# A change to a kernel

A Trainium2 kernel in raw Bass. Each change is traced through the code before it is run; then its result is given, and at the end why.

## The inputs

From the reference program:

~~~python
kernel_name = 'mk_seq_postln_d1_jaxref_r4_309a5f'
~~~

The reference program's inputs, by name, type and shape:

~~~text
L0_attn_x: float32 [8, 512, 256]
L0_attn_in_proj_w: float32 [512, 256]
L0_attn_in_proj_b: float32 [512]
L0_attn_conv_w: float32 [256, 1, 4]
L0_attn_conv_b: float32 [256]
L0_attn_bc_w: float32 [32, 256]
L0_attn_bc_b: float32 [32]
L0_attn_dt_w: float32 [256, 256]
L0_attn_dt_b: float32 [256]
L0_attn_A_log: float32 [256, 16]
L0_attn_D: float32 [256]
L0_attn_out_w: float32 [256, 256]
L0_attn_out_b: float32 [256]
L0_attn_ln_g: float32 [256]
L0_attn_ln_b: float32 [256]
L0_ffn_router_weight: float32 [8, 256]
L0_ffn_router_bias: float32 [8]
L0_ffn_gate_up_proj: float32 [8, 1024, 256]
L0_ffn_gate_up_proj_bias: float32 [8, 1024]
L0_ffn_down_proj: float32 [8, 256, 512]
L0_ffn_down_proj_bias: float32 [8, 256]
~~~

## The kernel

This version passes the check below. Parts that the changes do not touch are left out, as marked.

~~~python
from contextlib import ExitStack
import numpy as np
import concourse.bass as bass
from concourse import mybir
F32 = mybir.dt.float32
F32R = mybir.dt.float32r
BF16 = mybir.dt.bfloat16
U32 = mybir.dt.uint32
I32 = mybir.dt.int32
ALU = mybir.AluOpType
ACT = mybir.ActivationFunctionType
AX = mybir.AxisListType
P = 128
SEQS, LEN, D = 8, 512, 256
TOKENS = SEQS * LEN
STATE, TAPS = 16, 4
HALVES = D // P
CHPG = P // STATE
GROUPS = D // CHPG
SLOTS = STATE
TT = LEN // P
EPS = 1e-5
E, TOPK, INNER = 8, 4, 512
# ... lines 24 to 30 left out
CH = INNER // P
# ... lines 32 to 40 left out
    def at(self, d):
        return Seq(self.half, self.off + d)
class Round:
    FIRST, LAST = -1, SEQS + 1
    def __init__(self, seq, like):
        self.s, self.like = seq, like
# ... lines 47 to 52 left out
        self.last = like == Round.LAST
    def blocks(self):
        d, a, c = self.d, self.a, self.c
        scanning, over = d and self.b, d and not self.b
        return (["tr0", "tr1", "rt"] * d + ["in0", "in1"] * a + ["cnt"] * scanning + ["o0", "o1"] * c + ["cnt"] * over
                + ["cv0", "cv1", "dt0", "dt1", "bc", "in2", "in3"] * a)
    def block(self, name):
        start = sum(len(Round(Seq(0, i), i).blocks()) for i in range(Round.FIRST, self.like))
        k = start + self.blocks().index(name)
        return k % 2, k // 2 + 1
ROUNDS = [Round(Seq(0, i), i) for i in range(Round.FIRST, Round.LAST + 1)]
def constants():
# ... lines 65 to 69 left out
    c["ident"] = p[:, None] == col[None, :]
# ... lines 71 to 75 left out
    c["slot"] = np.broadcast_to(np.arange(TOPK)[:, None], (P, TOPK, E))
# ... lines 77 to 82 left out
assert EARLY_SEQS * LEN * TOPK - E * (TILE - 1) > (EARLY - 1) * TILE
TILES = TOKENS * TOPK // TILE + E
# ... lines 85 to 106 left out
FIRST_SMALL = (("ident", P), ("rate", GROUPS), ("b_bc", 2), ("b_or_c", 2), ("b_in", 4), ("b_conv", HALVES),
               ("b_dt", HALVES), ("skip", HALVES), ("taps", HALVES, TAPS))
SMALL = FIRST_SMALL + (("wr", KD, E), ("lower", E, E), ("upper", E, E), ("slot", TOPK, E), ("queue", E),
# ... lines 110 to 113 left out
def build(nc, ctx, ins, out):
# ... lines 115 to 123 left out
    def ps(name, cols, at=ctx):
# ... lines 125 to 127 left out
    bc_rows = nc.dram_tensor("bc_rows", [2, STATE, 2, LEN], F32).ap()
# ... lines 129 to 133 left out
    small = sb("small", sum(int(np.prod(shape)) for _, *shape in SMALL))
    at, small_parts = 0, {}
    for name, *shape in SMALL:
        small_parts[name] = part(small, at, *shape)
        at += int(np.prod(shape))
    (ident, raw_rate, b_bc, b_or_c, b_in, b_conv, b_dt, skip, tap, wr, lower, upper, slot, c_queue, c_spill, token,
     ln_g, ln_b, b_router) = small_parts.values()
    FIRST_COLS = sum(int(np.prod(shape)) for _, *shape in FIRST_SMALL)
# ... lines 142 to 153 left out
    expo = sb("expo", HALVES, LEN)
    rest = sb("rest", HALVES, LEN)
# ... lines 156 to 162 left out
    spot = sb("spot", TT, TOPK, E)
    spot_sum = sb("spot_sum", TT, TOPK)
    index = [sb(f"index{i}", TT * TOPK, dt=U32) for i in range(2)]
    last_index = sb("last_index", TT * TOPK, dt=U32)
# ... lines 167 to 174 left out
    taps = sb("taps", HALVES * TAPS, P, at=one)
# ... lines 176 to 182 left out
    A = KD * LEN
    xt = part(first_raw, 0, KD, LEN)
    xpad = part(first_raw, 2 * A, HALVES, TAPS - 1 + LEN)
    relu = part(first_raw, A, HALVES, LEN)
    xc = [sb(f"xc{i}", HALVES, LEN, at=one) for i in range(2)]
    sg = [sb(f"sg{i}", HALVES, LEN, at=one) for i in range(2)]
    RING, AHEAD = 4, 6
    SKEW = 14
    bc = [part(tile, SKEW, 2, 2, LEN).bitcast(F32) for tile in (first_wh, first_wl)]
    bc += [part(sb(f"bc{i}", 4 * LEN + 16, at=one), SKEW, 2, 2, LEN) for i in range(2, RING)]
    bc_out = sb("bc_out", LEN, at=one)
# ... lines 194 to 196 left out
    dt = [sb(f"dt{i}", HALVES, LEN, at=one) for i in range(2)]
    decay = [sb(f"decay{i}", 2, LEN, at=one) for i in range(AHEAD)]
    state = [sb(f"state{i}", 2, LEN, at=one) for i in range(4)]
    read = sb("read", 4, 2, LEN, at=one)
    w = sb("w", KD, NW, at=one)
    before = sb("before", P, dt=BF16, at=one)
# ... lines 203 to 206 left out
    y = part(y_or_rows, 0, HALVES, LEN)
# ... lines 208 to 218 left out
    x1t = sb("x1t", KD, LEN, at=one)
# ... lines 220 to 226 left out
    p_u = ps("p_u", HALVES * LEN, at=pone)
    p_bu = ps("p_bu", 2 * LEN, at=pone)
    p_y = [ps(f"p_y{i}", LEN, at=pone) for i in range(2)]
# ... lines 230 to 234 left out
    s_silu, s_exp, s_log, s_sg, s_rest, s_sum, s_dt, s_u = (
        sem(n) for n in ("s_silu", "s_exp", "s_log", "s_sg", "s_rest", "s_sum", "s_dt", "s_u"))
    s_put = [sem(f"s_put{i}") for i in range(2)]
    s_rep = [sem(f"s_rep{i}") for i in range(RING)]
    s_order, s_decay, s_bu, s_state, s_read, s_added = (
        sem(n) for n in ("s_order", "s_decay", "s_bu", "s_state", "s_read", "s_added"))
# ... lines 241 to 243 left out
    s_offset, s_t, s_less = sem("s_offset"), sem("s_t"), sem("s_less")
# ... lines 245 to 257 left out
    first_loads.append((small[:, 0:FIRST_COLS], ins["small"][:, 0:FIRST_COLS]))
    loads = [(w[:, k, DT_:NW], ins["weights"][k, :, DT_:NW]) for k in range(KD)]
    loads += [(reorder[:, :], ins["pick"]), (small[:, FIRST_COLS:], ins["small"][:, FIRST_COLS:]),
# ... lines 261 to 265 left out
    PAIRS = SLOTS // 2
    def arrived(eng, s, t):
        pair = t // 2
        eng.wait_ge(s_rep[pair % RING], 16 * (PAIRS // RING * s.n + pair // RING + 1))
    def row_of(t, which):
        return bc[t // 2 % RING][:, t % 2, which, :]
    def of_state(t, which):
        return row_of(t, which).unsqueeze(1).broadcast_to([P, HALVES, LEN])
    def halves_done(s, t):
        return HALVES * (SLOTS * s.n + t + 1)
    def flat(ap):
        return ap.rearrange("p a b -> p (a b)")
    def full(eng, r, name):
        bank, n = r.block(name)
        eng.wait_ge(bank_full[bank], n)
        return p_bank[bank], bank_read[bank]
    c_tile, past = part(flat(expo[:, :, :]), 0, PLANNED, E), part(flat(expo[:, :, :]), PLANNED * E, 2, PLANNED, E)
    t_expert, t_start, t_row, t_valid = (rest[:, 0, PLANNED * i:PLANNED * (i + 1)] for i in range(4))
    one_row, used, full_e, early_upto, early_first, tiles_e, done, upto, first, start_e = (
        rest[:, 1, E * i:E * (i + 1)] for i in range(10))
    pairs_f = rest[:, 1, 10 * E:10 * E + 1]
# ... lines 287 to 291 left out
    raw_w.append(sb("raw_w1", W_ALL, at=two))
    wh.append(sb("wh1", NWE, dt=F32R, at=two))
    wl.append(sb("wl1", NWE, dt=F32R, at=two))
    bias = [sb(f"bias{i}", 2, CH, at=two) for i in range(2)]
# ... lines 296 to 328 left out
    s_wh, s_wl, s_bias = sem("s_wh"), sem("s_wl"), sem("s_bias")
# ... lines 330 to 334 left out
    def list_tiles(dve, steps, lo, hi, upto, first, start):
# ... lines 336 to 342 left out
        dve.tensor_reduce(expert, up, AX.X, ALU.add)
# ... lines 344 to 347 left out
        yield from steps.step(dve.tensor_reduce(begin, down, AX.X, ALU.add))
        dve.tensor_scalar(expert, expert, float(QUEUE), float(-E * QUEUE), ALU.mult, ALU.add)
        yield from steps.step(dve.tensor_tensor(row, tile[:, :, 0], begin, ALU.subtract))
        yield from steps.step(dve.tensor_scalar(row, row, float(TILE), None, ALU.mult))
        yield from steps.step(dve.tensor_tensor(row, row, expert, ALU.add))
        yield from steps.step(dve.tensor_tensor(row, row, valid, ALU.mult))
        yield from steps.step(dve.tensor_scalar(row, row, float(E * QUEUE), None, ALU.add))
        yield from steps.step(dve.tensor_copy(row_i[:, lo:hi], row))
        dve.memset(scrap[:, 0:1], 0.0).then_inc(s_tables, 1)
    def plan_early(dve, steps):
# ... lines 358 to 363 left out
        yield from steps.step(dve.tensor_tensor_scan(early_upto[:, :], one_row[:, :], full_e[:, :], 0.0, ALU.mult, ALU.add))
# ... lines 365 to 367 left out
    def plan_rest(dve, steps):
        dve.tensor_scalar(done[:, :], early_first[:, :], -1.0, float(EARLY), ALU.mult, ALU.add)
        yield from steps.step(dve.tensor_tensor(used[:, :], base[:, :], c_queue[:, :], ALU.subtract))
        dve.tensor_scalar(done[:, :], done[:, :], 0.0, None, ALU.max)
        yield from steps.step(dve.tensor_scalar(used_i[:, :], used[:, :], float(TILE - 1), None, ALU.add))
# ... lines 373 to 376 left out
        yield from steps.step(dve.tensor_tensor_scan(upto[:, :], one_row[:, :], tiles_e[:, :], float(EARLY), ALU.mult, ALU.add))
        yield from steps.step(dve.tensor_tensor(first[:, :], upto[:, :], tiles_e[:, :], ALU.subtract))
        dve.tensor_scalar(pairs_f[:, :], upto[:, E - 1:E], -1.0, None, ALU.add)
# ... lines 380 to 389 left out
        at = slice(part * GU // 2, (part + 1) * GU // 2) if part < 2 else slice(GU, NWE)
        act.activation(wh[t.p][:, at], raw_w[t.p][:, at], ACT.Copy).then_inc(s_wh, 1)
    def rest_of_weights(dve, t, part):
        dve.wait_ge(s_wh, 3 * t.n + 1 + part)
        if part == 0:
            after(dve, s_gu, CH * (t.n - 1))
        if part == 2:
            after(dve, s_down, CH * (t.n - 1))
        at = slice(part * GU // 2, (part + 1) * GU // 2) if part < 2 else slice(GU, NWE)
        last = dve.tensor_tensor(wl[t.p][:, at], raw_w[t.p][:, at], wh[t.p][:, at].bitcast(F32), ALU.subtract)
        if part > 0:
            last.then_inc(s_wl, 1)
    def transpose_tile(pe, t):
        pe.wait_ge(s_rows[t.p], 16 * (t.use + 1))
        after(pe, s_xl, KD * t.n)
        for k in range(KD):
            for a in range(SUBS):
                mm = pe.transpose(p_x[k][:, a * P:(a + 1) * P], xq[t.p][:, a, k * P:(k + 1) * P], ident[:, :])
            mm.then_inc(s_tr, 1)
    AHEAD_OF_LOOP = CH
    def up_projection(pe, t, i):
        n = CH * t.n + i
        if i == 0:
            pe.wait_ge(s_xl, KD * (t.n + 1))
            pe.wait_ge(s_wl, 2 * t.n + 1)
        after(pe, s_up, n - 1)
        for to, at in ((p_g[i % 2], i * P), (p_up[i % 2], INNER + i * P)):
# ... lines 417 to 422 left out
    def read_gate(act, t, i):
# ... lines 424 to 428 left out
        act.activation(gate_v[i % 2][:, :], p_g[i % 2][:, :], ACT.Silu, bias=bias[t.p][:, 0, i:i + 1], scale=ALPHA)
    def read_up(act, t, i):
        act.activation(up_v[i % 2][:, :], p_up[i % 2][:, :], ACT.Identity, bias=bias[t.p][:, 1, i:i + 1])\
# ... lines 432 to 468 left out
    def read_bias(dve, t):
        dve.wait_ge(s_w[t.p], 16 * (t.use + 1))
        dve.tensor_scalar(bias[t.p][:, 0, :], raw_w[t.p][:, NWE:NWE + CH], ALPHA, None, ALU.mult)
        dve.tensor_scalar(bias[t.p][:, 1, :], raw_w[t.p][:, NWE + CH:NWE + 2 * CH], 1.0, None, ALU.add)
        dve.tensor_copy(b_down[t.p][:, :], raw_w[t.p][:, NWE + 2 * CH:W_ALL]).then_inc(s_bias, 1)
    def load_weights(sp, t):
        expert = sp.value_load(expert_i[0:1, bass.ds(t.n, 1)], min_val=0, max_val=E - 1)
        after(sp, s_wl, 2 * (t.n - 1))
# ... lines 477 to 493 left out
    def pe_stage1(pe):
        pe.wait_ge(s_set_dve, 1)
        for _ in range(WARM):
            pe.matmul(p_y[0][:, :], flat(squares[:, 0:1, 0:P]), flat(squares[:, 0:2, :]), start=True, stop=True)
        pe.wait_ge(s_first, FIRST_SETUP)
        def order_rate():
            pe.wait_ge(s_const, SETUP)
            for h in range(HALVES):
                mm = pe.transpose(p_y[h][0:STATE, 0:P], raw_rate[:, STATE * h:STATE * (h + 1)], ident[:, :])
# ... lines 503 to 512 left out
        def block(r, name):
            bank, n = r.block(name)
            after(pe, bank_read[bank], n - 1)
            return p_bank[bank], bank_full[bank]
# ... lines 517 to 522 left out
        def project(r, m):
            bank, done = block(r, f"in{m}")
# ... lines 525 to 527 left out
        def convolve(r, h, some):
            if r.like == Round.FIRST:
                pe.wait_ge(s_set_dve, 2)
            if 0 in some:
                bank, _ = block(r, f"cv{h}")
                src, n = r.block(f"in{h}")
                pe.wait_ge(bank_read[src], n)
            b, _ = r.block(f"cv{h}")
            for j in some:
                mm = pe.matmul(p_bank[b][:, :], taps[:, TAPS * h + j, :], xpad[:, h, j:j + LEN],
                               start=(j == 0), stop=(j == TAPS - 1))
            if TAPS - 1 in some:
                mm.then_inc(bank_full[b], 1)
        def from_xc(r, name, at, n):
            bank, done = block(r, name)
# ... lines 543 to 545 left out
        def sum_states(s, t):
            n = SLOTS * s.n + t
# ... lines 548 to 551 left out
            pe.wait_ge(s_read, n + 1)
            for h in range(HALVES):
                mm = pe.matmul(p_y[h][:, :], ident[:, :], read[:, t % 4, h, :], start=False, stop=(t == SLOTS - 1))
            mm.then_inc(s_added, 1)
        def project_out(r, b):
            bank, done = block(r, f"o{b}")
# ... lines 558 to 560 left out
            for i in range(2):
# ... lines 562 to 567 left out
                mm = pe.matmul(to, ident[:, :], x[:, 2 * b + i, :], start=False, stop=True)
            mm.then_inc(done, 1)
        def transpose_rows(r, k):
            bank, done = block(r, f"tr{k}")
            s = r.s.at(-2)
            pe.wait_ge(s_x1, s.n + 1)
            for t in range(TT):
                mm = pe.transpose(bank[:, t * P:(t + 1) * P], rows_of_seq(s)[:, t, k * P:(k + 1) * P], ident[:, :])
            mm.then_inc(done, 1)
        def route(r):
            bank, done = block(r, "rt")
            for k in range(KD):
                src, n = r.block(f"tr{k}")
                pe.wait_ge(bank_read[src], n)
            for t in range(TT):
                for k in range(KD):
                    mm = pe.matmul(bank[:, t * E:(t + 1) * E], x1t[:, k, t * P:(t + 1) * P], wr[:, k, :],
                                   start=(k == 0), stop=(k == KD - 1))
            mm.then_inc(done, 1)
        def count(r):
            bank, done = block(r, "cnt")
            pe.wait_ge(s_chosen, r.s.at(-2).n + 1)
            pe.matmul(bank[:, 0:(TT + 1) * E], before[:, :], flat(chosen[:, :, :]), start=True, stop=False,
                      skip_group_check=True)
            for t in range(TT):
                n = TT - t
                mm = pe.matmul(bank[:, (t + 1) * E:(TT + 1) * E], ones[:, :],
# ... lines 595 to 602 stand in the diff
                if r.like == SEQS and t == 1:
                    pe.wait_ge(s_bu, halves_done(r.s, -1))
                    transpose_tile(pe, Seq(0, 0))
                if t < 2 and r.c:
                    sum_states(r.s.at(-1), SLOTS - 2 + t)
                if r.d and t == 0 and r.like < SEQS:
                    transpose_rows(r, 0)
                    transpose_rows(r, 1)
                if r.d and t == 1:
                    route(r)
                if r.last and t == 1:
                    transpose_tile(pe, Seq(0, 1))
                if r.a and t == 2:
                    project(r, 0)
                    project(r, 1)
                if r.d and r.b and t == 2:
                    count(r)
                if r.c and t == 3:
                    project_out(r, 0)
                    project_out(r, 1)
                if r.like == SEQS and t == 4:
                    for i in range(AHEAD_OF_LOOP):
                        if i == 2:
                            count(r)
                        up_projection(pe, Seq(0, 0), i)
                        if i == 2:
# ... lines 629 to 634 stand in the diff
                if r.a and t in (5, 6):
                    half = TAPS // 2 * (t - 5)
                    convolve(r, 1, range(half, half + TAPS // 2))
                if r.like == Round.FIRST and t == 5:
                    order_rate()
                if r.a and t == 8:
                    for i in range(HALVES):
                        from_xc(r, f"dt{i}", DT_ + i * P, P)
                    from_xc(r, "bc", BC, 2 * STATE)
                if r.like == Round.FIRST and t == 9:
                    place_rate()
                if r.a and t in (10, 11):
                    project(r, t - 8)
                if t >= 2 and r.b:
                    if t == 2 and r.like == 0:
                        pe.wait_ge(s_set_dve, SET_DVE)
                    sum_states(r.s, t - 2)
    def act_stage1(act):
        first, second = Seq(0, 0), Seq(0, 1)
        def load_table(func):
            act.activation(table[:, :], table[:, :], func, scale=0.0).then_inc(s_table, 1)
        act.wait_ge(s_set_dve, 1)
# ... lines 657 to 663 left out
        def rate_exp():
            act.wait_ge(s_order, 2)
            act.activation(flat(rate[:, :, :]), p_u[:, 0:GROUPS], ACT.Exp).then_inc(s_set_act, 1)
        def store_in(r, m):
            s = r.s.at(1)
            bank, done = full(act, r, f"in{m}")
            if m == 2:
                after(act, s_y, s.n - 1)
            to = xpad[:, m, TAPS - 1:TAPS - 1 + LEN] if m < 2 else sg[s.p][:, m - 2, :]
            act.activation(to, bank[:, :], ACT.Identity, bias=b_in[:, m:m + 1]).then_inc(done, 1)
        def store_conv(r, h):
            s = r.s.at(1)
            bank, done = full(act, r, f"cv{h}")
            after(act, s_added, SLOTS * (s.n - 2) + 1)
            func = ACT.Silu if r.like == Round.FIRST else ACT.Identity
            act.activation(xc[s.p][:, h, :], bank[:, :], func, bias=b_conv[:, h:h + 1]).then_inc(done, 1)
        def silu(r):
            s = r.s.at(1)
            for name in ("cv0", "cv1"):
                bank, n = r.block(name)
                act.wait_ge(bank_read[bank], n)
            if r.like == Round.FIRST:
                act.activation(table[:, :], table[:, :], ACT.Copy).then_inc(s_silu, 1)
            else:
                act.activation(flat(xc[s.p][:, :, :]), flat(xc[s.p][:, :, :]), ACT.Silu).then_inc(s_silu, 1)
        def silu_gate(r):
            s = r.s.at(1)
            for name in ("in2", "in3"):
                bank, n = r.block(name)
                act.wait_ge(bank_read[bank], n)
            act.activation(flat(sg[s.p][:, :, :]), flat(sg[s.p][:, :, :]), ACT.Silu).then_inc(s_sg, 1)
        def store_dt(r, h):
            bank, done = full(act, r, f"dt{h}")
            if h == 0 and r.b:
                act.wait_ge(s_dt, r.s.n + 1)
            act.activation(relu[:, h, :], bank[:, :], ACT.Relu, bias=b_dt[:, h:h + 1])
            act.activation(expo[:, h, :], bank[:, :], ACT.Abs, bias=b_dt[:, h:h + 1]).then_inc(done, 1)
# ... lines 701 to 717 stand in the diff
            bank, done = full(act, r, "bc")
            if r.b:
                act.wait_ge(s_put[r.s.p], 16 * (r.s.use + 1))
            if r.like == Round.FIRST:
                act.wait_ge(s_set_dve, 3)
            act.activation(bc_out[0:2 * STATE, :], bank[0:2 * STATE, :], ACT.Identity, bias=b_bc2[0:2 * STATE, 0:1])\
               .then_inc(done, 1)
        def decays(s, t):
            after(act, s_state, halves_done(s, t - AHEAD))
            if t == 0:
                act.wait_ge(s_dt, s.n + 1)
            for h in range(HALVES):
                act.activation(decay[(SLOTS * s.n + t) % AHEAD][:, h, 1:LEN], dt[s.p][:, h, 1:LEN], ACT.Exp, scale=rate[:, h, t:t + 1])\
                   .then_inc(s_decay, 1)
        def load_x(r):
            s = r.s
            after(act, s_residual, s.n)
            act.dma_start(x[:, :, :], ins["x"][bass.ds(s.n, 1), :, :].rearrange("s (t p) d -> (s p) t d", p=P))\
               .then_inc(s_x, 16)
        def start_total(r):
            s = r.s.at(-1)
# ... lines 739 to 747 left out
        def variance(r, which):
            s = r.s.at(-1)
            if which == 0:
                for b in range(2):
                    bank, n = r.block(f"o{b}")
# ... lines 753 to 755 left out
            act.activation(neg_16th[:, which, :], row_sum[:, which, :], ACT.Copy, scale=-1.0 / (16 * D))
            act.activation(neg_mean[:, which, :], row_sum[:, which, :], ACT.Copy, scale=-1.0 / D).then_inc(s_mean, 1)
            act.wait_ge(s_mean, 2 * s.n + which + 1)
            for t in range(TT):
                last = act.activation(squares[:, t, :], z[:, t, :], ACT.Square, bias=neg_16th[:, which, t:t + 1],
                                      scale=1.0 / 16, accum_out=var[:, which, t:t + 1])
            last.then_inc(s_var, 1)
        def apply_norm(s, which, to, done):
            act.wait_ge(s_rstd, 2 * s.n + which + 1)
            for t in range(TT):
                last = act.activation(to[:, t, 0:D], z[:, t, :], ACT.Identity, bias=neg_mean[:, which, t:t + 1],
                                      scale=rstd[:, which, t:t + 1])
# ... lines 768 to 777 left out
        def router_exp(r):
            s = r.s.at(-2)
            act.wait_ge(s_rexp, 2 * s.n + 1)
            act.activation(flat(ex[:, :, :]), flat(ex[:, :, :]), ACT.Exp).then_inc(s_rexp, 1)
        DECAYS = {0: (2,), 1: (3,), 2: (4, 5), 3: (6,), 4: (7, 8), 5: (9, 10), 6: (11,), 9: (12,), 10: (13,),
                  12: (14,), 13: (15,)}
        for r in ROUNDS:
            for t in range(SLOTS):
# ... lines 786 to 792 left out
                    copy_product(act, first, 1)
                    for i in (2, 3):
                        read_gate(act, first, i)
                        read_up(act, first, i)
                    for k in range(KD):
                        copy_tile(act, second, k)
                    copy_product(act, first, 2)
                if r.d and t == 3:
                    router_exp(r)
                if r.a and t == 7:
                    store_conv(r, 1)
                    silu(r)
                    if r.b:
                        silu_gate(ROUNDS[ROUNDS.index(r) - 1])
                        load_table(ACT.Exp)
                    if r.like == Round.FIRST:
                        act.wait_ge(s_silu, 1)
                        load_table(ACT.Exp)
                if r.b and not r.a and t == 7:
                    silu_gate(ROUNDS[ROUNDS.index(r) - 1])
                if r.a and t == 9:
                    softplus_exp(r)
# ... lines 815 to 826 stand in the diff
                if r.next_b and r.b and t >= SLOTS - 2:
                    decays(r.s.at(1), t - SLOTS + 2)
                if r.a and r.b and t == 10:
                    softplus_log(r)
                if r.like == SEQS and t == 0:
                    act.wait_ge(s_read, SLOTS * (SEQS - 1) + 4 * RING - 4)
                    for i in range(3):
                        copy_weights(act, first, i)
                if r.last and t == 0:
                    copy_weights(act, second, 1)
                if r.d and t == 0:
                    store_x1t(r, 0)
                    store_x1t(r, 1)
                if r.a and t == 2:
                    store_in(r, 0)
                    store_in(r, 1)
                if r.c and r.b and t == 4:
                    take_out(r, 0)
                    take_out(r, 1)
                if r.a and t == 5:
                    store_conv(r, 0)
                if r.c and r.b and t == 5:
# ... lines 849 to 856 left out
                if r.like == Round.FIRST and t == 7:
# ... lines 858 to 870 left out
    def dve_setup(dve):
# ... lines 872 to 874 left out
        for i in range(HALVES * TAPS):
            dve.tensor_scalar(taps[:, i, :], ident[:, :], tap[:, i // TAPS, i % TAPS:i % TAPS + 1], None, ALU.mult)
        for h in range(2):
            last = dve.memset(xpad[:, h, 0:TAPS - 1], 0.0)
# ... lines 879 to 881 left out
        dve.tensor_reduce(b_bc2[:, :], b_bc[:, :], AX.X, ALU.add).then_inc(s_set_dve, 1)
# ... lines 883 to 885 left out
        for i in range(3):
# ... lines 887 to 889 left out
            steps.then(dve.scalar_tensor_tensor(b_parts[:, :], b_part[:, :], ident[:, i:i + 1], b_parts[:, :],
                                                ALU.mult, ALU.add))
    def dve_setup_rest(dve):
        dve.memset(neg_half[:, :], -0.5)
        for i, value in enumerate((-1.0 / (16 * D), -1.0 / D, EPS)):
            dve.memset(norm_c[:, i, :], value)
        dve.tensor_copy(base[:, :], c_queue[:, :])
        dve.tensor_scalar(lower[:, :, :], lower[:, :, :], -SMALLEST, None, ALU.mult)
        dve.tensor_copy(before[:, :], c_before)
        dve.tensor_copy(ones[:, :], ones_f)
        dve.memset(scrap[:, 2:3], 0.0).then_inc(s_left, 1)
        dve.memset(chosen[:, :, :], 0.0)
        for h in range(HALVES):
            dve.tensor_scalar(skip_w[:, h, :], ident[:, :], skip[:, h:h + 1], None, ALU.mult)
        dve.memset(y_or_rows[:, HALVES * LEN:], 0.0)
        for h in range(2):
            last = dve.memset(rows[h][:, :, :], 0.0)
        last.then_inc(s_set_dve, 1)
        for i in range(AHEAD):
            last = dve.memset(decay[i][:, :, 0:1], 0.0)
        last.then_inc(s_set_dve, 1)
    def negate_rate(dve):
        dve.wait_ge(s_set_act, 2)
        dve.tensor_scalar(rate[:, :, :], rate[:, :, :], -1.0, None, ALU.mult).then_inc(s_set_dve, 1)
    def dve_stage1(dve):
# ... lines 915 to 920 stand in the diff
        def add_log(r):
            s = r.s.at(1)
            dve.wait_ge(s_log, s.n + 1)
            dve.tensor_tensor(flat(relu[:, :, :]), flat(relu[:, :, :]), flat(logp[:, :, :]), ALU.add).then_inc(s_sum, 1)
        def scan_inputs(r):
            s = r.s.at(1)
            dve.wait_ge(s_sum, s.n + 1)
            dve.wait_ge(s_rest, s.n + 1)
            dve.tensor_tensor(flat(dt[s.p][:, :, :]), flat(relu[:, :, :]), flat(rest[:, :, :]),
                              ALU.subtract if r.like == Round.FIRST else ALU.add).then_inc(s_dt, 1)
        def drive(r):
            s = r.s.at(1)
            dve.wait_ge(s_dt, s.n + 1)
            dve.wait_ge(s_silu, s.n + 1)
            after(dve, s_bu, halves_done(s, -1))
            dve.tensor_tensor(p_u[:, :], flat(dt[s.p][:, :, :]), flat(xc[s.p][:, :, :]), ALU.mult).then_inc(s_u, 1)
        def weigh_inputs(s, t, h):
            if t == 0 and h == 0:
                dve.wait_ge(s_u, s.n + 1)
            if h == 0:
                arrived(dve, s, t)
            after(dve, s_state, halves_done(s, t - 2) + h + 1)
            dve.tensor_tensor(p_bu[:, h * LEN:(h + 1) * LEN], p_u[:, h * LEN:(h + 1) * LEN], row_of(t, 0), ALU.mult)\
               .then_inc(s_bu, 1)
        def scan(s, t, h):
            dve.wait_ge(s_bu, halves_done(s, t - 1) + h + 1)
            dve.wait_ge(s_decay, halves_done(s, t - 1) + h + 1)
            if h == 0:
                after(dve, s_read, SLOTS * s.n + t - 3)
            dve.tensor_tensor_scan(state[t % 4][:, h, :], decay[(SLOTS * s.n + t) % AHEAD][:, h, :], p_bu[:, h * LEN:(h + 1) * LEN],
                                   0.0, ALU.mult, ALU.add).then_inc(s_state, 1)
        def gate(r):
            s = r.s.at(-1)
            dve.wait_ge(s_added, SLOTS * (s.n + 1))
# ... lines 955 to 958 left out
        def residual(r):
            s = r.s.at(-1)
            dve.wait_ge(s_scaled, s.n + 1)
            for t in range(TT):
                last = dve.scalar_tensor_tensor(z[:, t, :], z[:, t, :], 1.0, x[:, t, :], ALU.mult, ALU.add,
                                                accum_out=row_sum[:, 1, t:t + 1])
            last.then_inc(s_residual, 1)
        def last_moments(k, which, some, source):
# ... lines 967 to 975 left out
            dve.tensor_scalar(last_mv[:, which, cols, 1], last_mv[:, which, cols, 1], EPS, None, ALU.add)
# ... lines 977 to 979 left out
        def last_norm1(r):
            half = TT // 2
            for b in range(2):
# ... lines 983 to 985 left out
                for t in some:
                    last = dve.scalar_tensor_tensor(z[:, t, :], bank[:, t % 2 * D:(t % 2 + 1) * D], last_neg[:, 0, t:t + 1],
                                                    ln_g[:, :], ALU.add, ALU.mult)
                last.then_inc(done, 1)
            for b in range(2):
                bank, n = r.block(f"o{b}")
                dve.wait_ge(bank_read[bank], n)
                dve.wait_ge(s_last_rstd, b + 1)
                for t in range(half * b, half * (b + 1)):
                    last = dve.scalar_tensor_tensor(z[:, t, :], z[:, t, :], rstd[:, 0, t:t + 1], x[:, t, :], ALU.mult, ALU.add)
            last.then_inc(s_last_z, 1)
        def last_norm2(r):
# ... lines 998 to 1002 left out
            for t in range(TT):
                last = dve.tensor_scalar(rows_of_seq(s)[:, t, 0:D], z[:, t, :], last_neg[:, 1, t:t + 1], rstd[:, 1, t:t + 1],
                                         ALU.add, ALU.mult)
            last.then_inc(s_x1, 1)
        def rank_experts(r, steps):
            s = r.s.at(-2)
            bank, done = full(dve, r, "rt")
            dve.tensor_tensor(lg[:, :, :], bank[:, 0:TT * E].rearrange("p (t e) -> p t e", e=E),
                              b_router[:, :].unsqueeze(1).broadcast_to([P, TT, E]), ALU.add).then_inc(done, 1)
            b, n = r.block("rt")
# ... lines 1013 to 1019 left out
            yield from steps.step(dve.tensor_reduce(rank[:, :, :], cmp[:, :, :, :], AX.X, ALU.add))
            dve.tensor_scalar(chosen[:, 0:TT, :], rank[:, :, :], float(TOPK), None, ALU.is_lt).then_inc(s_chosen, 1)
            dve.tensor_tensor(ex[:, :, :], lg[:, :, :], top[:, :].unsqueeze(2).broadcast_to([P, TT, E]), ALU.subtract)\
               .then_inc(s_rexp, 1)
        def weigh_experts(r, steps):
# ... lines 1025 to 1028 left out
            yield from steps.step(dve.tensor_reduce(den[:, 0, :], ex[:, :, :], AX.X, ALU.add))
            yield from steps.step(dve.reciprocal(den[:, 1, :], den[:, 0, :]))
            dve.tensor_tensor(rows_of_seq(s)[:, :, COL_WEIGHT:COL_WEIGHT + E], ex[:, :, :],
                              den[:, 1, :].unsqueeze(2).broadcast_to([P, TT, E]), ALU.mult)
        def take_counts(r, steps):
            bank, done = full(dve, r, "cnt")
            steps.then(dve.tensor_tensor(place[:, :, :], bank[:, 0:TT * E].rearrange("p (t e) -> p t e", e=E),
                                         base[:, :].unsqueeze(1).broadcast_to([P, TT, E]), ALU.add))
            dve.tensor_tensor(base[:, :], base[:, :], bank[:, TT * E:(TT + 1) * E], ALU.add).then_inc(done, 1)
        def places(r, steps):
            s = r.s.at(-2)
            yield from steps.step(dve.tensor_tensor(spot[:, :, :, :], rank[:, :, :].unsqueeze(2).broadcast_to([P, TT, TOPK, E]),
                                         slot[:, :, :].unsqueeze(1).broadcast_to([P, TT, TOPK, E]), ALU.is_equal))
            yield from steps.step(dve.tensor_tensor(spot[:, :, :, :], spot[:, :, :, :],
                                         place[:, :, :].unsqueeze(2).broadcast_to([P, TT, TOPK, E]), ALU.mult))
            yield from steps.step(dve.tensor_reduce(spot_sum[:, :, :], spot[:, :, :, :], AX.X, ALU.add))
        plan_steps = Steps(dve, s_plan, 0, 0)
        plan = plan_early(dve, plan_steps)
        early, second = Seq(0, 0), Seq(0, 1)
        for r in ROUNDS:
            for t in range(SLOTS):
                if r.like == Round.FIRST and t == 2:
                    dve_setup_rest(dve)
                    make_padding(dve)
                if r.b:
# ... lines 1054 to 1064 stand in the diff
                if r.like == SEQS and t == 3:
                    for k in range(KD):
                        rest_of_tile(dve, early, k)
                    read_bias(dve, early)
                    copy_tokens(dve, early)
                    last_norm1(r)
                    last_norm2(r)
                if r.like == SEQS and t == 10:
                    for i in (0, 1):
                        clip_up(dve, early, i)
                        product_of_chunk(dve, early, i)
                if r.last and t == 2:
                    rest_of_product(dve, early, 0)
                if r.d and t == 3:
                    take_counts(r, route_steps)
                if r.last and t == 3:
                    b, n = r.block("cnt")
                    dve.wait_ge(bank_read[b], n)
                    dve.tensor_copy(base_i[:, :], base[:, :]).then_inc(s_ends, 1)
                    rest_of_product(dve, early, 1)
                    rest_of_weights(dve, second, 0)
                    rest_of_weights(dve, second, 1)
                    for k in range(KD):
                        rest_of_tile(dve, second, k)
                    for i in (2, 3):
                        clip_up(dve, early, i)
                        product_of_chunk(dve, early, i)
                    rest_of_product(dve, early, 2)
                if r.d and t == 6:
                    weave(weigh_experts(r, route_steps), places(r, route_steps))
                    assert route_steps.k == ROUTE_STEPS
                    dve.tensor_copy(index_of(r.s.at(-2))[:, :], flat(spot_sum[:, :, :])).then_inc(s_index, 1)
                if r.like == Round.FIRST and t == 10:
# ... lines 1098 to 1103 left out
                if r.like == Round.FIRST and t == 13:
# ... lines 1105 to 1107 left out
                if r.a and t == SLOTS - 1:
# ... lines 1109 to 1113 left out
    def pool_stage1(pool):
        pool.wait_ge(s_set_dve, SET_DVE)
        def read_state(s, t):
            n = SLOTS * s.n + t
            pool.wait_ge(s_state, halves_done(s, t))
            after(pool, s_added, n - 3)
            pool.tensor_tensor(read[:, t % 4, :, :], state[t % 4][:, :, :], of_state(t, 1), ALU.mult).then_inc(s_read, 1)
        def softplus_rest(r):
            s = r.s.at(1)
            pool.wait_ge(s_less, s.n)
            pool.tensor_tensor(rest[:, :, :], rest[:, :, :], expo[:, :, :], ALU.add).then_inc(s_rest, 1)
        def power(s, which):
            pool.wait_ge(s_var, 2 * s.n + which + 1)
            pool.tensor_tensor(rstd[:, which, :], var[:, which, :], norm_c[:, 2, :], ALU.add).then_inc(s_eps, 1)
# ... lines 1128 to 1131 left out
                .then_inc(s_rstd, 1)
        def last_power(k, which, some):
            pool.wait_ge(s_last_eps, k + 1)
            pool.tensor_tensor(rstd[:, which, some], last_mv[:, which, some, 1], neg_half[:, some], ALU.pow)\
                .then_inc(s_last_rstd, 1)
        def scale(r):
            s = r.s.at(-1)
            pool.wait_ge(s_normed1, s.n + 1)
            pool.tensor_tensor(z[:, :, :], z[:, :, :], ln_g[:, :].unsqueeze(1).broadcast_to([P, TT, D]), ALU.mult)\
                .then_inc(s_scaled, 1)
        def add_offset(r):
            s = r.s.at(-1)
            pool.wait_ge(s_x, 16 * (s.n + 1))
            pool.tensor_tensor(x[:, :, :], x[:, :, :], ln_b[:, :].unsqueeze(1).broadcast_to([P, TT, D]), ALU.add)\
                .then_inc(s_offset, 1)
        def scatter(s, some):
            if 0 in some:
                pool.wait_ge(s_index, s.n + 1)
                after(pool, s_scrap, s.n)
                pool.tensor_tensor(scrap[:, 1:2], neg_half[:, 0:1], neg_half[:, 0:1], ALU.mult).then_inc(s_scrap, 1)
            for i in some:
                pool.indirect_dma_start(queues, bass.IndirectOffsetOnAxis(ap=index_of(s)[:, i:i + 1], axis=0),
# ... lines 1154 to 1159 stand in the diff
            pool.wait_ge(s_bu, halves_done(r.s, t))
            if r.d and t == 2:
                pool.wait_ge(s_rexp, 2 * r.s.at(-2).n + 1)
            if r.like == SEQS - 1 and t == 2:
                pool.wait_ge(s_tables, 1)
            if r.d and t == 6:
                pool.wait_ge(s_index, r.s.at(-2).n + 1)
            if r.c and t == 8:
                pool.wait_ge(s_residual, r.s.at(-1).n + 1)
            if r.a and t == 12:
                pool.wait_ge(s_dt, r.s.at(1).n + 1)
            if r.a and t == 15:
                pool.wait_ge(s_u, r.s.at(1).n + 1)
        def release_rows(r):
            s = r.s.at(-3)
            pool.wait_ge(s_scat[s.p], 16 * TT * TOPK * (s.use + 1))
            pool.wait_ge(s_total[s.p], 16 * (s.use + 1))
            pool.wait_ge(s_left, s.n + 1)
# ... lines 1178 to 1185 stand in the diff
                    scatter(r.s.at(-3), LATE_SCATTERS[t])
                if r.c and r.b and t == 12:
                    power(r.s.at(-1), 1)
                if r.b:
                    while_scanning(r, t)
                if t == 0 and r.c:
                    read_state(r.s.at(-1), SLOTS - 1)
                if t > 0 and r.b:
                    read_state(r.s, t - 1)
                if r.a and r.b and t == 10:
                    softplus_rest(r)
                if r.d and r.a and t == SLOTS - 1:
# ... lines 1198 to 1213 stand in the diff
                    scale(r)
            if r.last:
                scatter(r.s.at(-2), range(TT * TOPK // 2))
        def scatter_rest():
            scatter(ROUNDS[-1].s.at(-2), range(TT * TOPK // 2, TT * TOPK))
        return scatter_rest
    def sp_stage1(sp):
        def load_sequence(r):
            s = r.s.at(1)
            if r.like > Round.FIRST:
                bank, n = Round(r.s.at(-1), r.like - 1).block("in3")
                sp.wait_ge(bank_full[bank], n)
            sp.dma_start(xt[:, :, :], ins["x_t"][bass.ds(s.n, 1), :, :].rearrange("s (k p) l -> (s p) k l", p=P))\
              .then_inc(s_xt, 16)
        def put(r):
            s = r.s.at(1)
            after(sp, s_read, SLOTS * (s.n - 1))
            bank, n = r.block("bc")
            sp.wait_ge(bank_read[bank], n)
            sp.dma_start(bc_rows[s.p, :, :, :].rearrange("n i l -> i n l"), bc_out[0:2 * STATE, :]).then_inc(s_put[s.p], 16)
        def replicate(s, pair):
            if pair == 0:
                sp.wait_ge(s_put[s.p], 16 * (s.use + 1))
            after(sp, s_read, SLOTS * s.n + 2 * (pair - RING + 1))
            rows_of = bc_rows[s.p, 2 * pair:2 * pair + 2, :, :]
            sp.dma_start(bc[pair % RING][:, :, :, :], rows_of.unsqueeze(0).broadcast_to([P, 2, 2, LEN]))\
              .then_inc(s_rep[pair % RING], 16)
        for i in range(Round.FIRST, SEQS):
            r = Round(Seq(0, i), i)
            if r.like == Round.FIRST:
# ... lines 1244 to 1248 left out
            for pair in range(PAIRS):
                if i == SEQS - 1 and pair == RING:
# ... lines 1251 to 1258 left out
    def last_pair(eng):
        return eng.value_load(pairs_i[0:1, 0:1], min_val=TOKENS * TOPK // TILE // 2 - 1, max_val=TILES // 2 - 1)
# ... lines 1261 to 1271 left out
    def pe_stage2(pe):
        ends = []
        def down_projection(t, i):
            n = CH * t.n + i
            if i == 0:
                if not has_earlier(t):
                    for name in ("rt", "cnt"):
                        bank, k = Round(Seq(0, Round.LAST), Round.LAST).block(name)
                        pe.wait_ge(bank_read[bank], k)
                pe.wait_ge(s_wl, 2 * t.n + 2)
# ... lines 1282 to 1305 left out
    def act_stage2(act):
        ends = []
        def weigh_output(t):
            act.wait_ge(s_share, t.n + 1)
            for a in range(SUBS):
                if a % 2 == 0:
                    act.wait_ge(s_o, 2 * t.n + a // 2 + 1)
                last = act.activation(output_of(t)[:, a, :], output_of(t)[:, a, :], ACT.Copy, scale=share[t.p][:, a:a + 1])
# ... lines 1314 to 1339 left out
    def dve_stage2(dve, plan_steps):
        ends = []
        plan = plan_rest(dve, plan_steps)
        def read_output(t):
            for b in range(2):
                if b == 0:
                    dve.wait_ge(s_down, CH * (t.n + 1))
                dve.scalar_tensor_tensor(output_of(t)[:, 2 * b:2 * b + 2, :], p_o[b][:, :].rearrange("p (a d) -> p a d", d=D),
                                         1.0 / ALPHA, b_down[t.p][:, :].unsqueeze(1).broadcast_to([P, 2, D]),
                                         ALU.mult, ALU.add).then_inc(s_o, 1)
        for t in tiles(dve, ends):
            later = has_earlier(t)
            for i in range(CH):
# ... lines 1353 to 1355 left out
                if isinstance(t.half, int):
                    for _ in range(4):
                        next(plan, None)
                if i == 0 and later:
                    rest_of_weights(dve, t, 2)
# ... lines 1361 to 1367 left out
                if i == 2 and later:
                    rest_of_weights(dve, t.at(1), 0)
                    rest_of_weights(dve, t.at(1), 1)
# ... lines 1371 to 1376 left out
    def pool_stage2(pool, scatter_rest):
        ends = []
        def add_output(t):
# ... lines 1380 to 1386 left out
            for a in range(SUBS):
                pool.indirect_dma_start(total, bass.IndirectOffsetOnAxis(ap=tokens_of(t)[:, a:a + 1], axis=0),
                                        output_of(t)[:, a, :], None, compute_op=ALU.add).then_inc(s_add[t.p], 16)
# ... lines 1390 to 1399 left out
    def sp_stage2(sp):
# ... lines 1401 to 1404 left out
        def scattered(seqs):
            for i in range(2):
                sp.wait_ge(s_scat[i], 16 * TT * TOPK * ((seqs + 1 - i) // 2))
        bank, n = ROUNDS[SEQS - 1].block("in3")
# ... lines 1409 to 1431 left out
    with nc.Block() as block:
        @block.tensor
        def _(pe):
            pe_stage1(pe)
            pe_stage2(pe)
        @block.scalar
        def _(act):
            act_stage1(act)
            act_stage2(act)
        @block.vector
        def _(dve):
            dve_stage2(dve, dve_stage1(dve))
        @block.gpsimd
        def _(pool):
            pool_stage2(pool, pool_stage1(pool))
        @block.sync
        def _(sp):
# ... lines 1449 to 1464 left out
    with nc.Block() as block:
        @block.sync
        def _(sp):
# ... lines 1468 to 1475 left out
        @block.vector
        def _(dve):
            for s in range(SEQS):
# ... lines 1479 to 1487 left out
                dve.tensor_scalar(mv3[:, s, :, 1], mv3[:, s, :, 1], EPS, None, ALU.add)
                dve.tensor_scalar(neg_mean3[:, s, :], mv3[:, s, :, 0], -1.0, None, ALU.mult).then_inc(s_eps3, 1)
        @block.gpsimd
        def _(pool):
# ... lines 1492 to 1496 left out
        @block.scalar
        def _(act):
            for s in range(SEQS):
                act.wait_ge(s_rstd3, s + 1)
                for t in range(TT):
                    last = act.activation(sums[s][:, t, :], sums[s][:, t, :], ACT.Identity,
                                          bias=neg_mean3[:, s, t:t + 1], scale=rstd3[:, s, t:t + 1])
                last.then_inc(s_normed, 1)
def kernel(**inputs):
    import concourse.bacc as bacc
    from concourse.bass_utils import run_bass_kernel_spmd
    i = {k.split("_", 2)[2] if k.startswith("L0_attn") else k[3:]: np.asarray(v) for k, v in inputs.items()}
# ... lines 1509 to 1513 left out
    small = {
# ... lines 1515 to 1522 left out
        "taps": np.ascontiguousarray(i["conv_w"].reshape(HALVES, P, TAPS).transpose(1, 0, 2)),
# ... lines 1524 to 1527 left out
    arrays = {
# ... lines 1529 to 1531 left out
        "small": np.concatenate([small[name].reshape(P, -1) for name, *_ in SMALL], axis=1),
# ... lines 1533 to 1544 left out
    out = nc.dram_tensor("out", (SEQS, LEN, D), F32, kind="ExternalOutput").ap()
# ... lines 1546 to 1548 left out
~~~

## The check

Each version is built for the chip and then run in the instruction-level simulator with its race detector on. The run must end, and the outputs must be finite and agree with the reference within bounds. A version can fail by a data race, a semaphore race, a deadlock, NaN or inf, wrong values, a read of memory that it has not written, or a refusal by the build. The simulator fills memory that was never written with NaN and refuses most reads of bytes that still belong to an earlier tile. The race detector takes semaphore waits and drains, with what follows from them, as order. Queue order serves between TensorE's matmuls and transposes, except in the row-tile case below; on another engine it does not order a compute instruction's write after an earlier compute instruction's read, whatever the distance. It also counts as data races, when nothing orders them, two engines on one PSUM bank and 32-partition quadrant, reads included; two matmuls from different row tiles of one tiling mode into one bank and quadrant; and two Pool instructions in which different Q7 cores both read or both write the same 16 partitions, the cores being counted from each operand's start partition. A wait on an engine's compute instruction covers its earlier compute instructions. Most reads of SBUF or PSUM bytes last written under another tensor's name are refused, padding included.

## Change 1, to the kernel above

~~~diff
--- before.py
+++ after.py
@@ -595,8 +595,13 @@
                                chosen[:, t:t + 1, :].broadcast_to([P, n, E]), start=False, stop=(t == TT - 1),
                                skip_group_check=True)
             mm.then_inc(done, 1)
+        def keep_warm(r, name):
+            bank, _ = block(r, name)
+            pe.matmul(bank[:, :], ident[:, :], flat(taps[:, 0:TAPS, :]), start=True, stop=True)
         for r in ROUNDS:
             for t in range(SLOTS):
+                if r.like == SEQS - 1 and t >= SLOTS - 3 or r.like == SEQS and t == 3:
+                    keep_warm(ROUNDS[-2], "tr0" if r.like < SEQS else "o0")
                 if r.like == SEQS and t == 0:
                     transpose_rows(r, 0)
                     transpose_rows(r, 1)
@@ -629,6 +634,7 @@
                             transpose_rows(ROUNDS[-1], 0)
                             transpose_rows(ROUNDS[-1], 1)
                 if r.last and t == 4:
+                    keep_warm(r, "cnt")
                     count(r)
                 if r.a and t == 4:
                     convolve(r, 0, range(TAPS))
@@ -701,17 +707,22 @@
         def softplus_exp(r):
             s = r.s.at(1)
             bank, n = r.block("dt1")
+            if r.like == Round.FIRST:
+                store_bc(r)
             act.wait_ge(bank_read[bank], n)
             act.activation(flat(expo[:, :, :]), flat(expo[:, :, :]), ACT.Exp, scale=-1.0).then_inc(s_exp, 1)
+            if r.like == Round.FIRST:
+                return
             store_bc(r)
             act.wait_ge(s_exp, s.n + 1)
             act.activation(flat(rest[:, :, :]), flat(expo[:, :, :]), ACT.Identity, bias=1.0).then_inc(s_t, 1)
-            if r.like > Round.FIRST:
-                act.wait_ge(s_t, s.n + 1)
-                act.activation(flat(rest[:, :, :]), flat(rest[:, :, :]), ACT.Identity, bias=1.0, scale=-1.0).then_inc(s_less, 1)
+            act.wait_ge(s_t, s.n + 1)
+            act.activation(flat(rest[:, :, :]), flat(rest[:, :, :]), ACT.Identity, bias=1.0, scale=-1.0).then_inc(s_less, 1)
         def softplus_log(r):
             if r.d:
                 full(act, r, "rt")
+            if r.like == Round.FIRST:
+                act.wait_ge(s_exp, 1)
             act.activation(flat(logp[:, :, :]), flat(expo[:, :, :]), ACT.Ln, bias=1.0).then_inc(s_log, 1)
         def store_bc(r):
             s = r.s.at(1)
@@ -815,12 +826,14 @@
                     if r.like == Round.FIRST:
                         softplus_log(r)
                         rate_exp()
-                if r.a and t in (11, 12):
+                if r.a and r.b and t in (11, 12):
                     store_in(r, t - 9)
                 if r.like == Round.FIRST and t == SLOTS - 1:
                     act.wait_ge(s_set_dve, SET_DVE)
                     for i in range(2):
                         decays(r.s.at(1), i)
+                    for m in (2, 3):
+                        store_in(r, m)
                 if r.b:
                     for i in DECAYS.get(t, ()):
                         decays(r.s, i)
@@ -915,6 +928,8 @@
         dve_setup(dve)
         def softplus_rest(r):
             s = r.s.at(1)
+            dve.wait_ge(s_exp, s.n + 1)
+            dve.tensor_scalar(flat(rest[:, :, :]), flat(expo[:, :, :]), 1.0, None, ALU.add).then_inc(s_t, 1)
             dve.wait_ge(s_t, s.n + 1)
             dve.scalar_tensor_tensor(flat(rest[:, :, :]), flat(rest[:, :, :]), -1.0, flat(expo[:, :, :]),
                                      ALU.add, ALU.subtract).then_inc(s_rest, 1)
@@ -1054,11 +1069,13 @@
                     for h in range(HALVES):
                         weigh_inputs(r.s, t, h)
                 if r.like == SEQS and t == 2:
-                    dve.wait_ge(s_read, SLOTS * (SEQS - 1) + 4 * (RING - 1))
-                    for i in range(3):
+                    dve.wait_ge(s_read, SLOTS * SEQS)
+                    for i in range(2):
                         rest_of_weights(dve, early, i)
                 if r.c and t == 2:
                     gate(r)
+                if r.like == SEQS and t == 2:
+                    rest_of_weights(dve, early, 2)
                 if r.d and t == 2:
                     route_steps = Steps(dve, s_route, r.s.at(-2).n, ROUTE_STEPS)
                     weave(rank_experts(r, route_steps), *[plan] * (r.like == SEQS - 1))
@@ -1154,6 +1171,7 @@
                                         rows_of_seq(s)[:, i // TOPK, :], None).then_inc(s_scat[s.p], 16)
         SCATTERS = {8: (0, 1, 2), 10: (3,), 12: (4, 5)}
         BEHIND_DRIVE = (6,)
+        NEXT_TO_LAST = {8: range(7)}
         LAST_SCATTERS = {13: range(TT * TOPK)}
         LATE_SCATTERS = {2: (7, 8, 9), 3: (10,), 4: (11, 12), 5: (13,), 6: (14, 15)}
         def while_scanning(r, t):
@@ -1178,8 +1196,9 @@
             pool.tensor_tensor(scrap[:, 2:3], neg_half[:, 0:1], neg_half[:, 0:1], ALU.mult).then_inc(s_left, 1)
         for r in ROUNDS:
             for t in range(SLOTS):
-                if r.d and r.a and t in SCATTERS:
-                    scatter(r.s.at(-2), SCATTERS[t])
+                scatters = NEXT_TO_LAST if r.like == SEQS - 1 else SCATTERS
+                if r.d and r.b and t in scatters:
+                    scatter(r.s.at(-2), scatters[t])
                 if r.like == SEQS and t in LAST_SCATTERS:
                     scatter(r.s.at(-2), LAST_SCATTERS[t])
                 if r.e and r.b and t in LATE_SCATTERS:
@@ -1198,16 +1217,17 @@
                     scatter(r.s.at(-2), BEHIND_DRIVE)
                 if r.e and r.b and t == 9:
                     release_rows(r)
+                if r.like == SEQS and t == 0:
+                    pool.wait_ge(s_wl, 1)
                 if r.c and t == 0:
                     add_offset(r)
                 if r.like == SEQS and t == 0:
-                    scatter(r.s.at(-3), range(0, 3))
+                    scatter(r.s.at(-3), range(7, 12))
                     last_power(0, 0, slice(0, TT // 2))
-                    scatter(r.s.at(-3), range(3, 4))
                     last_power(1, 0, slice(TT // 2, TT))
-                    scatter(r.s.at(-3), range(4, 7))
+                    scatter(r.s.at(-3), range(12, 14))
                     last_power(2, 1, slice(0, TT))
-                    scatter(r.s.at(-3), range(7, TT * TOPK))
+                    scatter(r.s.at(-3), range(14, TT * TOPK))
                 if r.c and r.b and t == 6:
                     power(r.s.at(-1), 0)
                 if r.c and r.b and t == 7:
~~~

### Trace

1. The hunks in order.
 - PE: new `keep_warm` writes a whole bank of `p_bank` from `ident` and `taps`. It is called in round SEQS-1 (t 13..15) and round SEQS (t 3) with `ROUNDS[-2]`, and in the last round before `count`.
 - ACT `softplus_exp`: in the FIRST round `store_bc` moves ahead of the Exp, and the `s_t`/`rest` activation is dropped.
 - ACT `softplus_log`: FIRST waits `s_exp >= 1`.
 - ACT `store_in` 2, 3 of the FIRST round moves from t 11, 12 to t 15.
 - DVE `softplus_rest`: new wait on `s_exp`, new `tensor_scalar` into `rest` incrementing `s_t`.
 - DVE early weights: wait raised to `s_read >= SLOTS*SEQS` = 128; part 2 moves after `gate`.
 - Pool: scatters redistributed, a wait on `s_wl >= 1`, the ranges of round SEQS at t 0 changed.

2. `keep_warm` and the bank. `ROUNDS` runs like = -1..9, so `ROUNDS[-2]` is like 8 = SEQS. `block(r, name)` does `after(pe, bank_read[bank], n - 1)`, so the bank's previous use has been read. In round 7, t 13..15, "tr0" of round 8 is its first block. Round 7 has d, a false (like+1 = 8 is no sequence), b, c: blocks tr0, tr1, rt, cnt, o0, o1, all consumed by t about 5. The bank is therefore free and its next writer is `transpose_rows(r, 0)` on PE at round 8 t 0, same queue. The matmul does not increment `bank_full`, so counts stay. Is the data overwritten before any read? The real transposes cover all TT*P = 512 columns and reset by transpose.

3. Round 8, t 3: `keep_warm(..., "o0")`. Round 8's blocks: d, a false, b false, c: tr0, tr1, rt, o0, o1, cnt. The start parity is common; rt is the third, o0 the fourth, so o0 shares tr1's bank, not rt's. The call stands at the top of t 3, after route at t 1, and `project_out(r, 0)` follows at t 3. The `after` wait inside it is the one `project_out` would make anyway. tr1's read is by ACT `store_x1t(r, 1)` at t 0, and route has already waited for it. No new dependence arises. Does `project_out` begin with start=True? Lines 558-567 are left out, yet the block was previously reused after another writer's data, so it must reset.

4. Last round, t 4: `keep_warm(r, "cnt")` directly before `count(r)`, which takes the same wait. Round 9 blocks: tr0, tr1, rt, cnt. `count` writes (TT+1)*E = 40 columns with start=True, and only those are read by `take_counts`. Is a bank of `p_bank` also in use by stage 2 by then? `down_projection` waits for `bank_read` of "rt" and "cnt" before using them, so those banks are handed over afterwards. The cnt bank is the tr1 bank; `store_x1t(r,1)` read it, covered by n-1. Operands: `ident` [128,128], `flat(taps[:, 0:TAPS, :])` [128,512], F32 one bank. `taps` lives in `one`, written by `dve_setup` and long waited for; its memory lasts through stage 1. Legal.

5. FIRST softplus on ACT. `store_bc` calls `full(act, r, "bc")`, and PE issues dt0, dt1, bc at t 8. Bank waits: FIRST's blocks are in0, in1, cv0, cv1, dt0, dt1, bc, in2, in3 at banks 0,1,0,1,0,1,0,1,0. bc needs dt0's read, done by `store_dt(r,0)`, which precedes. `store_bc` waits `s_set_dve >= 3`; that was already there in the FIRST case, supplied by DVE setup without reference to `s_exp`. Exp then increments `s_exp` to 1, and `softplus_log` waits 1.

6. `s_t` in FIRST: DVE `tensor_scalar` increments it to 1, for s.n = 0, then waits `s_t >= 1`. Previously ACT gave that increment. In later rounds ACT increments once each and Pool does rest. Two engines now increment `s_t`: DVE 0→1, ACT 1→2. Could ACT's `act.wait_ge(s_t, s.n + 1)` with s.n = 1 be met by different increments? It requires both, value 2. Could DVE's wait for 1 be met by ACT's increment? ACT's round 0 activation comes after the FIRST round's `decays(.., 0)`, which waits `s_dt >= 1`, which follows `scan_inputs` waiting `s_rest >= 1`, which follows DVE's wait. So ordered. `s_t` elsewhere: ACT only.

7. Data of `rest`/`expo` in FIRST. DVE reads `expo` after `s_exp >= 1`; ACT Ln reads `expo` too, read-read. `rest` is written first by DVE. The two-step value: (1+e) - 1 - e, same as before. `tensor_scalar(…, 1.0, None, ALU.add)` is legal. Next write to `expo`: `store_dt` in round 0 waits `s_dt >= 1`. ACT's own Ln read before that write is followed by `s_log`, which `add_log` waits before `s_sum` and `s_dt`. Covered.

8. `store_in` 2, 3 at t 15 of FIRST. PE `project(r, 2)` and `project(r, 3)` at t 10, 11: in2 on bank 1 needs dt1's read, in3 on bank 0 needs bc's. dt1's occurs at ACT t 8, bc's at t 9. In order: ACT at t 15 first waits `s_set_dve >= SET_DVE`, then `decays(.., 0)` waits `s_dt >= 1`. Does `s_dt` depend on in2/in3 being stored? DVE chain: `s_t`, `s_rest`, `s_log`, none. Does SET_DVE depend on PE after in2? `negate_rate` waits `s_set_act >= 2`, from `rate_exp`, which waits `s_order` 2 (PE `order_rate` t 5, `place_rate` t 9, before t 10). Round 0 on PE: blocks in0, in1 follow in3 and need their reads, supplied by ACT at t 15. `drive` needs `s_silu`, present. SP's `load_sequence` waits `bank_full` of in3, from PE. No cycle. `silu_gate(FIRST)` in round 0 at t 7 waits the in3 read.

9. DVE early weights: `s_read >= 128` at round 8 t 2. Pool gives the 128th read at `read_state(r.s.at(-1), 15)` in round 8, t 0. Before it on Pool at t 0: in loop order, scatters conditions, then `while_scanning` (r.b false), then `read_state`, and only later the `s_wl` wait. The read needs `s_state` full and `s_added` ≥ 124, supplied by PE. Pool then waits `s_wl >= 1`, which DVE's part 1 increments (`part > 0`). DVE's part 1 waits `s_wh` 2, from ACT's round 8 t 0 `copy_weights`, which waits `s_read >= 16*7+12 = 124`. No cycle through Pool so far.

10. Does DVE before t 2 of round 8 need Pool work behind the `s_wl` wait? Behind it: `add_offset`, scatters 7..15 of s.at(-3), `last_power`. `gate` comes after parts 0 and 1; `rank_experts` later. At round 8 t < 2 nothing printed on DVE waits for `s_offset` or `s_last_rstd`. ACT's `copy_weights` at t 0 precedes or neighbours `store_x1t`, left out. ACT's `s_read >= 124` is unaffected. `raw_w` loads on SP do not depend on Pool's new wait in print.

11. Part 2 after `gate`: `gate` waits `s_added >= 16*8`, PE `sum_states` 14, 15 at round 8 t 0, 1. PE at t 1 of round 8 runs `transpose_tile(pe, Seq(0,0))` before `sum_states(…, 15)`. That waits `s_rows[0] >= 16`, the load of the first tile by SP, which needs the scatters through `scattered(...)` and the planned early tiles. `EARLY_SEQS` decides which sequences. If the early load needs s.at(-3) of round 8 (sequence 5), its scatters 7..15 come after Pool's `s_wl` wait. `s_wl` comes from DVE parts 0, 1, which need `s_read` 128, not `s_added` 128; the read needs `s_added >= 124`, from round 7's t 13 sum and before. So no cycle: part 2 was put behind `gate` and Pool waits only 1.

12. Scatter coverage. The gate is now `r.d and r.b`: rounds 2..7 (round 7 has no a). Round 7 scatters sequence 5 elements 0..6 at t 8; round 8 does 7..11, 12..13, 14..15. Total 16. BEHIND_DRIVE (6) needs r.a, false in round 7, and range(7) includes 6. For rounds 2..6 sets unchanged. `scatter` with 0 waits `s_index >= 6`, given by DVE at round 7 t 6; at Pool t 8 fine, and `while_scanning` t 6 waits it too. `after(pool, s_scrap, s.n)` unchanged. In round 7 LATE_SCATTERS cover sequence 4. Rows reuse: `release_rows` at t 9 in round 7 handles sequence 4; sequence 5's rows and `s_scat` parity differ from 4's. `s_scat[1]` for sequence 5 now increments earlier, with sequence 3 already released in round 6.

13. `wh` and `wl` share bytes with `bc`: `bc` 0 and 1 are `first_wh`, `first_wl` bitcasts. Part 0..2 write `wl`; slot 12..15 pairs 6, 7 use bc[2], bc[3]; the stronger wait only adds order. Part 2's `wl` write after `gate` is still the same engine after that wait. Its reader waits `s_wl >= 2`: increments at parts 1 and 2, unchanged count.

14. Weighing: the riskiest additions are Pool's `s_wl` wait and the shared `s_t`; the first closes because parts 0 and 1 precede `gate`, the second by the `s_rest`/`s_dt` chain. Forecast: the version passes, some doubt staying with left-out lines.

Verdict before the run: it passes the check (chance of passing: 76 in 100).

### Result

The version failed with a data race.

~~~text
RaceCondition: Single-core race (core 0)
WRITE(raw_w1) without proper synchronization with prior op READ(taps) which is PE instruction #744, but this WRITE is only synchronized with PE instructions through #735. The current op is SDMA packets on HWDGE queue of SP (qSPDynamicHW) engines 0,1,2,3,4,5,6,7,8,9,10,11,12,13,14,15 (#91 on engine 0).
Prior Instruction I-1135 :  PE Matmult wait:S[bank_read1]>=56 out=[dt.float32@p_bank1_set:[[512, 128], [1, 512]]] in=[dt.float32@taps_set:[[1024, 128], [1, 512]], dt.float32@small_set:[[922, 128], [1, 128]]] start_tensor_calc=True stop_tensor_calc=True tile_size=(128, 128) tile_position=(0, 0) 
Current Instruction I-8053 :  SP DMACopy out=[dt.float32@raw_w1_set:[[3336, 128], [1, 3336]], R64[SP_bcreg0_lo:SP_bcreg0_hi]] in=[dt.float32@in_w_experts_set:R[SP_tmp_8051][[3336, 128], [1, 3336]], R64[SP_bcreg0_lo:SP_bcreg0_hi]] queue=qSPDynamicHW mode=Copy oob_is_err=True cce_op=AluOpType.bypass single_packet=False ant_dge_precooked=True  update:S[s_w1]+=16
~~~

## Trying a fix

SP's DMA into `raw_w1` is ordered after PE only through #735, while PE #744 still reads `taps`. `raw_w1` belongs to scope `two`, `taps` to scope `one`, and they share bytes. Blocks before round 8 number 9+9+11+75+6=110, so its `o0` is block 113: `p_bank1`, use 57, hence the wait for 56. #744 is therefore the `keep_warm` of round 8, t 3. Counting back over `route`'s eight matmuls, #735 ends `sum_states` of state 15. Formerly the last read of `taps` was round 6's `convolve`; the operand in `keep_warm` set the race off. Its `cnt` call in the last round has the same slip. A repair can supply an operand that outlives stage 1. `ident` does, and one edit mends every call; a later DMA wait would have to touch left-out lines.

~~~diff
--- before.py
+++ after.py
@@ -598,5 +598,5 @@
         def keep_warm(r, name):
             bank, _ = block(r, name)
-            pe.matmul(bank[:, :], ident[:, :], flat(taps[:, 0:TAPS, :]), start=True, stop=True)
+            pe.matmul(bank[:, :], ident[:, :], ident[:, :].unsqueeze(1).broadcast_to([P, TT, P]), start=True, stop=True)
         for r in ROUNDS:
             for t in range(SLOTS):
~~~

No late PE instruction reads `taps` any more, and `ident` lies in `small`, which later transposes read as well. The repeated view still gives TT*P = 512 columns, and `count` already passes a broadcast 3-D moving operand beside a flat output, so the build should take it. No semaphore count or allocation changes. The remaining risk is a second race among the moved scatters, weights or softplus steps that this one hid, partly behind left-out lines. Chance of passing: 85 in 100.

The patched version passed the check.

The run confirms that the operand of `keep_warm` was the fault. The patch cures it on the simulator (not run on a chip), adds no wait and keeps all warming calls. The `cnt` call was not tested alone. One claim is false: "a later DMA wait would have to touch left-out lines". `load_weights` is printed, but waiting there for the last `count` would deadlock: `copy_weights(act, second, 1)` needs the load and precedes the last round's `store_x1t`, for which PE waits in `route` before it reaches `count`.

## Why change 1 failed

The rule comes from the message: a write over bytes with an earlier unordered read is a race. Before the change the last read of `taps` was round 6's `convolve`. It stands earlier in PE's queue than #735, so the order that the message reports for SP covers it.

On a chip the DMA's own data is unaffected and only the warming product could be garbage. The passing version leaves another throwaway product in that bank, so the contents are not used: checker only (not run).

The trace in hindsight. Step 4 failed: "`taps` lives in `one`, written by `dve_setup` and long waited for; its memory lasts through stage 1." It checked who wrote the operand, not who overwrites its bytes next, and took stage 1 to end after the last `keep_warm`. Step 3 checked only banks for the "o0" call, the one reported, so its "No new dependence arises." is false.

Printed code showed the overlap in time. `copy_weights(act, second, 1)` at `r.last and t == 0` reads `raw_w[1]` and stands in ACT's queue before the last round's `store_x1t`, for which PE's `route` waits at t 1. The load must therefore land inside stage 1, before PE reaches the last `keep_warm` at t 4. The only wait printed in `load_weights` is `after(sp, s_wl, 2 * (t.n - 1))`, which is zero for tile 1, and nothing in the diff adds an SP wait on the new reads.

Step 14 ranked the Pool and `s_t` waits as riskiest and left out `taps`. The patched version passed with both of those left as the change made them.

To carry over. When a change adds a later read of a stage-scoped buffer, even for a throwaway result, find which next-stage tile takes its bytes and whether that tile's first write is ordered, directly or through other waits, after the new last reader.
